# A change to a kernel

A Trainium2 kernel in raw Bass. Each change is traced through the code before it is run; then its result is given, and at the end why.

## The inputs

From the reference program:

~~~python
kernel_name = 'mk_decoder_preln_d1_seqx_r8_f0fbf6'
~~~

The reference program's inputs, by name, type and shape:

~~~text
x: float32 [4, 512, 128]
ctx_1024: float32 [4, 77, 128]
L0_attn_W_query: float32 [128, 128]
L0_attn_W_key: float32 [128, 128]
L0_attn_W_value: float32 [128, 128]
L0_xattn_fm_w: float32 [8, 8]
L0_xattn_fm_b: float32 [8]
L0_xattn_fc_w: float32 [128, 256]
L0_xattn_fc_b: float32 [128]
L0_ffn_Wqkv: float32 [6, 128, 3072]
L0_ffn_q_scale: float32 [6, 64]
L0_ffn_k_scale: float32 [6, 64]
L0_ffn_Wo: float32 [6, 1024, 128]
L0_ffn_ln_g: float32 [6, 128]
L0_ffn_ln_b: float32 [6, 128]
L0_ffn_W1: float32 [6, 128, 682]
L0_ffn_b1: float32 [6, 682]
L0_ffn_W2: float32 [6, 341, 128]
L0_ffn_b2: float32 [6, 128]
~~~

## The kernel

This version passes the check below. Parts that the changes do not touch are left out, as marked.

~~~python
from contextlib import ExitStack
import numpy as np
import concourse.bass as bass
from concourse import mybir
ALU = mybir.AluOpType
ACT = mybir.ActivationFunctionType
AX = mybir.AxisListType
F32 = mybir.dt.float32
F32R = mybir.dt.float32r
I32 = mybir.dt.int32
P = 128
D = 128
BATCH, SEQ = 4, 512
GPB = SEQ // P
DEPTH = 6
NIT = DEPTH * BATCH
HEADS, DH = 16, 64
INNER = HEADS * DH
# ... lines 19 to 22 left out
CTX = 77
XH, XE, XF = 16, 8, 16
ATT_SCALE = 1.0 / float(np.sqrt(128.0))
NEG = -1e30
RSQRT_MAGIC = float(0x5F3759DF)
LN_EPS = 1e-5
# ... lines 29 to 31 left out
def rotary_tables():
# ... lines 33 to 37 left out
    base = ((half + f(0.4 * DH)) / f(1.4 * DH)).astype(f)
    power = ((t - SEQ // 2) / f(WIN // 2)).astype(f)
    scale = np.power(base[None, :].astype(np.float64), power[:, None].astype(np.float64))
    cos, sin = np.cos(ang), np.sin(ang)
    kinds = []
    for s in (8.0 * scale, 1.0 / scale):
        kinds.append(np.concatenate([cos * s, cos * s], 1))
        kinds.append(np.concatenate([sin * s, -sin * s], 1))
    tab = np.stack(kinds, 1).astype(f)
    return np.ascontiguousarray(tab.reshape(GPB, P, 4, DH).transpose(1, 2, 0, 3))
def window_masks():
    m = np.zeros((2, P, 2, 64), np.float32)
    q = np.arange(WIN)[:, None]
    c = np.arange(WIN)[None, :]
    blk = np.concatenate([np.where(c >= q, 0.0, NEG), np.where(c <= q, 0.0, NEG)], 1)
    for first in range(2):
        for hp in range(2):
            for wpar in range(2):
                rows = slice(hp * 64 + wpar * 32, hp * 64 + wpar * 32 + 32)
                for half in range(2):
                    b = blk.copy()
                    if first and half == 0 and wpar == 0:
                        b[:, :WIN] = NEG
                    m[first, rows, half, :] = b
    return np.ascontiguousarray(m.reshape(2, P, P).transpose(1, 0, 2))
# ... lines 63 to 70 stand in the diff
    if isinstance(value, int) and value <= 0:
        return
    eng.wait_ge(semaphore, value)
def rsqrt_guess(v, y, w):
    return v.tensor_scalar(y.bitcast(I32), w.bitcast(I32), -0.5, RSQRT_MAGIC, ALU.mult, ALU.add)
def rsqrt_step(v, n, y, w, t):
    if n == 0:
        return v.scalar_tensor_tensor(out=t, in0=y, scalar=-0.5, in1=y, op0=ALU.mult, op1=ALU.mult)
    if n == 1:
        return v.tensor_tensor(t, t, w, ALU.mult)
    return v.scalar_tensor_tensor(out=y, in0=t, scalar=1.5, in1=y, op0=ALU.add, op1=ALU.mult)
def bcast(ap, axis, n):
    u = ap.unsqueeze(axis)
    shape = list(u.shape)
    shape[axis] = n
    return u.broadcast_to(shape)
def rows(dram, n):
    return bass.AP(tensor=dram.tensor, offset=dram.offset, ap=[[0, n]] + [list(x) for x in dram.ap])
def decoder(nc, a, out):
    with ExitStack() as ctx:
        def sb(name, shape, dt=F32):
            return ctx.enter_context(nc.sbuf_tensor(name, shape, dt))
        k = dict(
            bank=[ctx.enter_context(nc.psum_tensor(f"bank{i}", [P, 512], F32)) for i in range(8)],
# ... lines 95 to 101 stand in the diff
            mask=sb("mask", [P, 2, P]),
            w_hi=nc.dram_tensor("proj_w_high", [DEPTH, P, 3 * INNER], F32, kind="Internal").ap(),
            w_lo=nc.dram_tensor("proj_w_low", [DEPTH, P, 3 * INNER], F32, kind="Internal").ap(),
            rot=sb("rot", [P, DEPTH, 4, GPB * DH]),
        )
        with ExitStack() as part:
# ... lines 108 to 134 stand in the diff
    raw = sb("raw", [P, 3, INNER])
# ... lines 136 to 149 stand in the diff
    mqk = sb("mqk", [P, P])
    wvT = sb("wvT", [P, P])
    cx = sb("cx", [CTX, BATCH, D])
    cxs = sb("cxs", [CTX, D])
# ... lines 154 to 161 stand in the diff
    va = sb("va", [P, GPB, D])
    eq = sb("eq", [P, 2, SEQ])
    pa = sb("pa", [P, 2, SEQ])
    paT = sb("paT", [P, 2, SEQ])
# ... lines 166 to 184 stand in the diff
    s_pv, s_att = sem("pv_made"), sem("att_added")
# ... lines 186 to 223 stand in the diff
                    sp.dma_start(raw[:, c, :], a["L0_ffn_Wqkv"][layer, :, INNER * c:INNER * (c + 1)]).then_inc(s_raw[c], 16)
                for c in range(3):
                    sp.wait_ge(s_low, 3 * layer + (c + 1))
# ... lines 227 to 281 stand in the diff
                for i in range(GPB):
                    pe.matmul(bank[3 + i][:, 0:P * (i + 1)], qp[:, P * i:P * i + P], xnT[:, 0:P * (i + 1)],
                              start=True, stop=True).then_inc(s_sc, 1)
                pe.wait_ge(s_va, cnt(b, 1, 1))
                for i in range(GPB):
                    pe.wait_ge(s_pa, cnt(b, GPB, i + 1))
                    if i >= 2:
                        pe.wait_ge(s_paT, cnt(b, GPB, i - 1))
                    tb = bank[7] if i % 2 == 0 else bank[1]
                    for c in range(i + 1):
                        last = pe.transpose(tb[:, P * c:P * c + P], pa[:, i % 2, P * c:P * c + P], ident[:, :])
                    last.then_inc(s_paT_p, 1)
                    pe.wait_ge(s_paT, cnt(b, GPB, i + 1))
                    if i >= 2:
                        pe.wait_ge(s_att, cnt(b, GPB, i - 1))
                    for c in range(i + 1):
# ... lines 298 to 384 stand in the diff
                    if i >= 2:
                        act.wait_ge(s_paT_p, cnt(b, GPB, i - 1))
                    act.activation(pa[:, i % 2, 0:w], bank[3 + i][:, 0:w], ACT.Exp, bias=amax[:, i:i + 1],
                                   scale=ATT_SCALE, accum_out=asum[:, i:i + 1]).then_inc(s_pa, 1)
                    act.wait_ge(s_paT_p, cnt(b, GPB, i + 1))
                    if i >= 2:
# ... lines 391 to 429 stand in the diff
            def link(ins, wait=True):
                links[0] += 1
# ... lines 432 to 452 stand in the diff
                    link(dve.reciprocal(ainv[:, i:i + 1], asum[:, i:i + 1]))
# ... lines 454 to 470 stand in the diff
                        link(dve.tensor_reduce(xmax[:, n % 2, :], sc, AX.X, ALU.max))
                        if n >= 2:
                            dve.wait_ge(s_xp, cnt(b, N, n - 1))
                        dve.tensor_tensor(xd[:, n % 2, :].rearrange("p (h s) -> p h s", h=4), sc,
# ... lines 475 to 504 stand in the diff
        return part.enter_context(nc.sbuf_tensor(name, shape, dt))
    def sem(name):
        return part.enter_context(nc.semaphore(name))
    xT = sb("xT", [P, 2, SEQ + 1], F32R)
    xs = sb("xs", [P, 2, D])
    xs_part = sb("xs_part", [P, 2, 2, D], F32R)
    w_hi = sb("w_hi", [P, 3 * INNER], F32R)
    w_lo = sb("w_lo", [P, 3 * INNER], F32R)
    wo = sb("wo", [P, PAIRS, D])
    w1 = sb("w1", [P, 2 * FF])
    w2 = sb("w2", [P, 3, D])
    lng = sb("lng", [P, 1])
    lnb = sb("lnb", [P, 1])
    b1c = sb("b1c", [P, 6])
# ... lines 519 to 542 left out
    st = sb("st", [P, GPB, 6])
    mv = sb("mv", [P, GPB, 2])
    lw = sb("lw", [P, 3, GPB])
# ... lines 546 to 555 left out
    s = {key: sem(name) for key, name in names.items()}
# ... lines 557 to 573 left out
    shifted = [sem(f"values_shifted_{j}") for j in range(GPB)]
# ... lines 575 to 581 left out
        for it in range(FIRST_LOOP):
# ... lines 583 to 585 left out
        for it in (NIT, NIT + 1):
            body(it)
    with nc.Block() as block:
        @block.sync
        def _(sp):
            def load(layer, part_no):
                cols = slice(INNER * part_no, INNER * (part_no + 1))
                for dst, src in ((w_hi, k["w_hi"]), (w_lo, k["w_lo"])):
                    sp.dma_start(dst[:, cols].bitcast(F32), src[layer, :, cols]).then_inc(s[("wq_in", "wk_in", "wv_in")[part_no]], 16)
            def load_wo(layer):
                sp.dma_start(wo[:, :, :], w_d["Wo"][layer, :, :].rearrange("(c p) d -> p c d", p=P)).then_inc(s["wo_in"], 16)
            def load_ffn(layer):
                sp.dma_start(w1[:, :], w_d["W1"][layer, :, :]).then_inc(s["wf_in"], 16)
                w2_d = w_d["W2"][layer, :, :]
                sp.dma_start(w2[:, 0:2, :], w2_d[0:2 * P, :].rearrange("(c p) d -> p c d", p=P)).then_inc(s["wf_in"], 16)
                lo, m = FCH[2]
                sp.dma_start(w2[0:m, 2, :], w2_d[lo:lo + m, :]).then_inc(s["wf_in"], 16)
                col = lambda v, n: v.rearrange("(p o) -> p o", o=1)
                sp.dma_start(lng[:, :], col(w_d["ln_g"][layer, :], 1)).then_inc(s["wf_in"], 16)
                sp.dma_start(lnb[:, :], col(w_d["ln_b"][layer, :], 1)).then_inc(s["wf_in"], 16)
                b1 = w_d["b1"][layer, :]
                for n in range(2):
                    sp.dma_start(b1c[:, 3 * n:3 * n + 2],
                                 b1[FF * n:FF * n + 2 * P].rearrange("(c p) -> p c", p=P)).then_inc(s["wf_in"], 16)
                    sp.dma_start(b1c[0:m, 3 * n + 2:3 * n + 3], col(b1[FF * n + lo:FF * n + lo + m], 1)).then_inc(s["wf_in"], 16)
                sp.dma_start(w2[m:m + 1, 2, :], w_d["b2"][layer:layer + 1, :]).then_inc(s["wf_in"], 16)
            with nc.allow_non_contiguous_dma(reason="bias columns"):
# ... lines 613 to 616 left out
                def shift_values(it, j):
                    q = Step(it, j)
                    sp.wait_ge(s["v_r"], q.count(2, 0, 2))
                    if j > 0:
                        sp.dma_start(v_back[0:WIN, j, :], v_own[P - WIN:P, j - 1, :]).then_inc(shifted[j], 16)
                    sp.dma_start(v_back[WIN:P, j, :], v_own[0:P - WIN, j, :]).then_inc(shifted[j], 16)
                def layer_rows(layer):
                    g = BATCH * GPB * layer
                    for row in range(BATCH):
                        for j in range(GPB):
                            if layer > 0 and row == 1 and j == 0:
                                sp.wait_ge(s["wo_p"], g)
                                load_wo(layer)
                            shift_values(BATCH * layer + row, j)
                            if layer > 0 and row == 2 and j == 0:
                                sp.wait_ge(s["fadd"], BATCH * layer)
                                load_ffn(layer)
                layer_rows(0)
                for layer in range(1, DEPTH):
                    for n in range(3):
                        sp.wait_ge(s["proj"], NPROJ * (BATCH * GPB * layer - 1) + 2 * n + 2)
                        load(layer, n)
                    layer_rows(layer)
            sp.wait_ge(s["sum_r"], 1)
            sp.dma_start(out.rearrange("b (j p) d -> p (b j) d", p=P), skip[:, :, :]).then_inc(s["stored"], 16)
            sp.wait_ge(s["stored"], 16)
        @block.tensor
        def _(pe):
# ... lines 645 to 714 left out
            def scores(q, half):
# ... lines 716 to 735 left out
                last.then_inc(s["sc"], 1)
# ... lines 737 to 858 left out
        def _(act):
            def copy_x(q):
# ... lines 861 to 864 left out
                act.copy(xs_part[:, q.par(2), 0, :], stream[:, q.slot(2), :]).then_inc(s["xs_r"], 1)
            def shift_x(q):
# ... lines 867 to 871 left out
                src = bank[7][:, 0:2 * P].rearrange("p (n t) -> p n t", n=2)
                act.copy(xT[0:64, :, lo:lo + P], src[0:64])
                act.copy(xT[64:P, :, lo + 1:lo + 1 + P], src[64:P]).then_inc(s["xt_r"], 1)
            def store_qkT(q, n):
# ... lines 876 to 878 left out
                src = bank[2 + half][:, :].rearrange("p (c t) -> p c t", c=4)
                if kind == 0:
                    dst = qT[:, 4 * half:4 * half + 4, :]
                else:
                    lo = WIN + P * q.idx(-2)
                    dst = kT[:, 4 * half:4 * half + 4, lo:lo + P]
                act.copy(dst, src).then_inc(s["qkT_r"], 1)
# ... lines 886 to 895 left out
            def exponentials(q, half):
                act.wait_ge(s["dif"], q.count(2, -2, half + 1))
                need(act, s["pT_p"], q.count(2, -4, half + 1))
                act.activation(prob[:, q.par(-2), 512 * half:512 * half + 512], sdif[:, half, :],
                               ACT.Exp).then_inc(s["ex"], 1)
            def store_att(q, half):
                act.wait_ge(s["av"], q.count(2, -3, half + 1))
                need(act, s["aT_p"], q.count(2, -4, half + 1))
                act.copy(att[:, 512 * half:512 * half + 512], bank[6 if half == 0 else 4][:, :]).then_inc(s["av_r"], 1)
# ... lines 905 to 908 left out
            def store_values(q, n):
# ... lines 910 to 912 left out
                act.copy(v_own[:, q.idx(0), 512 * n:512 * n + 512], bank[n % 2][:, :]).then_inc(s["v_r"], 1)
            def ffn_job(q, n):
# ... lines 915 to 919 left out
                if n == 0:
                    act.copy(f_xT[0:64, 0:SEQ], bank[7][0:64, :])
                    act.copy(f_xT[64:P, 1:SEQ + 1], bank[7][64:P, :]).then_inc(s["f1"], 1)
                elif n == 1:
                    act.copy(f_x[:, :, :].rearrange("p j d -> p (j d)"), bank[7][:, :]).then_inc(s["f2"], 1)
                elif n == 2:
                    act.activation(f_nT[:, :], bank[7][:, :], ACT.Identity, bias=lnb[:, 0:1],
                                   scale=lng[:, 0:1]).then_inc(s["f4"], 1)
                elif n in (3, 5, 7):
                    c = (n - 3) // 2
                    m = FCH[c][1]
                    act.activation(f_h[0:m, c, :], bank[7][0:m, :], ACT.Gelu,
                                   bias=b1c[0:m, 3 + c:4 + c]).then_inc(s["fg"], 1)
                elif n < 9:
# ... lines 934 to 937 left out
                    act.activation(f_v[0:m, c % 2, :], bank[7][0:m, :], ACT.Identity,
                                   bias=b1c[0:m, c:c + 1]).then_inc(s["fv"], 1)
# ... lines 940 to 942 left out
            def copy_row(it):
# ... lines 944 to 946 left out
                act.copy(f_x[:, :, :], stream[:, bass.ds(((it - 2) % BATCH) * GPB, GPB), :]).then_inc(s["fx"], 1)
# ... lines 948 to 995 left out
        def _(pool):
            def normalise(q, kind):
# ... lines 998 to 1000 left out
                pool.tensor_tensor(x, x, bcast(nrm[:, q.par(-1), HEADS * kind:HEADS * (kind + 1)], 2, DH),
                                   ALU.mult).then_inc(s["qkn"], 1)
            def low_x(q):
# ... lines 1004 to 1006 left out
                pool.tensor_tensor(xs_part[:, q.par(1), 1, :], xs[:, q.par(1), :],
                                   xs_part[:, q.par(1), 0, :].bitcast(F32), ALU.subtract).then_inc(s["xlo"], 1)
            def ffn_product(q, c):
# ... lines 1010 to 1013 left out
                pool.tensor_tensor(f_h[0:m, c, :], f_h[0:m, c, :], f_v[0:m, c % 2, :], ALU.mult).then_inc(s["fh"], 1)
            def normalise_prob(q, half):
                pool.wait_ge(s["ps"], q.count(2, -2, half + 1))
                x = prob[:, q.par(-2), 512 * half:512 * half + 512].rearrange("p (c s) -> p c s", s=64)
                pool.tensor_tensor(x, x, bcast(pinv[:, half, :], 2, 64), ALU.mult).then_inc(s["pn"], 1)
            def rotate(q, kind):
                pool.wait_ge(s["ab"], q.count(4, 0, 2 * kind + 2))
                x = qk_c[:, q.par(0), kind, :]
                pool.tensor_tensor(x, x, qk_s[:, kind, :], ALU.add).then_inc(s["rotd"], 1)
# ... lines 1023 to 1049 left out
        def _(dve):
            links = [0]
            def link(ins):
                links[0] += 1
                ins.then_inc(s["link"], 1)
                return links[0]
            def linked(n):
                dve.wait_ge(s["link"], n)
            norm_link = [0]
            def norm_step(q, n):
# ... lines 1060 to 1071 left out
                ins = rsqrt_step(dve, (n - 2) % 3, y, w, ntmp[:, :])
                if n == 10:
                    ins.then_inc(s["nr"], 1)
                else:
                    norm_link[0] = link(ins)
            def score_mask(q, half):
                dve.wait_ge(s["sc"], q.count(2, -2, half + 1))
                need(dve, s["ex"], q.count(2, -3, half + 1))
                ins = dve.tensor_tensor(sdif[:, half, :].rearrange("p (c s) -> p c s", s=P),
                                        bank[4 + half][:, :].rearrange("p (c s) -> p c s", s=P),
                                        bcast(mask[:, 1 if q.idx(-2) == 0 else 0, :], 1, 4), ALU.add)
                ins.then_inc(s["sub"], 1)
# ... lines 1084 to 1087 left out
            def score_sub(q, half, after):
                linked(after)
                x = sdif[:, half, :].rearrange("p (c s) -> p c s", s=64)
                dve.tensor_tensor(x, x, bcast(smax[:, half, :], 2, 64), ALU.subtract).then_inc(s["dif"], 1)
# ... lines 1092 to 1095 left out
            def prob_inv(q, half, after):
                linked(after)
                need(dve, s["pn"], q.count(2, -3, half + 1))
                dve.reciprocal(pinv[:, half, :], psm[:, half, :]).then_inc(s["ps"], 1)
# ... lines 1100 to 1111 left out
            def sin_part(q, n):
# ... lines 1113 to 1116 left out
                dst = qk_s[:, kind, 512 * half:512 * half + 512].rearrange("p (h r d) -> p h r d", r=2, d=DH // 2)
# ... lines 1118 to 1169 left out
            def body(it):
                links[0] = 0
                for j in range(GPB):
# ... lines 1173 to 1190 left out
                    norm = ffn_norm(q)
# ... lines 1192 to 1227 left out
                    dve.sem_inc(s["link"], -links[0])
# ... lines 1229 to 1254 left out
~~~

## The check

Each version is built for the chip and then run in the instruction-level simulator with its race detector on. The run must end, and the outputs must be finite and agree with the reference within bounds. A version can fail by a data race, a semaphore race, a deadlock, NaN or inf, wrong values, a read of memory that it has not written, or a refusal by the build. The simulator fills memory that was never written with NaN and refuses most reads of bytes that still belong to an earlier tile. The race detector takes semaphore waits and drains, with what follows from them, as order. Queue order serves between TensorE's matmuls and transposes, except in the row-tile case below; on another engine it does not order a compute instruction's write after an earlier compute instruction's read, whatever the distance. It also counts as data races, when nothing orders them, two engines on one PSUM bank and 32-partition quadrant, reads included; two matmuls from different row tiles of one tiling mode into one bank and quadrant; and two Pool instructions in which different Q7 cores both read or both write the same 16 partitions, the cores being counted from each operand's start partition. A wait on an engine's compute instruction covers its earlier compute instructions. Most reads of SBUF or PSUM bytes last written under another tensor's name are refused, padding included.

## Change 1, to the kernel above

~~~diff
--- before.py
+++ after.py
@@ -63,8 +63,10 @@
 def causal_mask():
     q = np.arange(P)[:, None]
     return np.where(np.arange(P)[None, :] <= q, 0.0, NEG).astype(np.float32)
-def head_mask():
-    return (np.arange(P)[:, None] // XE == np.arange(XH)[None, :]).astype(np.float32)
+def feature_heads():
+    return ((np.arange(P)[:, None] % (4 * XF)) // XF == np.arange(4)[None, :]).astype(np.float32)
+def feature_signs():
+    return np.where(np.arange(P)[:, None] % XF < XE, 1.0, -1.0).astype(np.float32)
 def cnt(it, per, c):
     return it * per + c
 def need(eng, semaphore, value):
@@ -95,7 +97,8 @@
             table_d=nc.inline_tensor(rotary_tables(), "rotary_const").ap(),
             mask_d=nc.inline_tensor(window_masks(), "mask_const").ap(),
             causal_d=nc.inline_tensor(causal_mask(), "causal_const").ap(),
-            hmask_d=nc.inline_tensor(head_mask(), "head_const").ap(),
+            head_d=nc.inline_tensor(feature_heads(), "head_const").ap(),
+            sign_d=nc.inline_tensor(feature_signs(), "sign_const").ap(),
             stream=sb("stream", [P, BATCH * GPB, D]),
             skip=sb("skip", [P, BATCH * GPB, D]),
             ident=sb("ident", [P, P]),
@@ -108,27 +111,16 @@
             front(nc, part, a, k)
         with ExitStack() as part:
             stack(nc, part, a, k, out)
-def layer_norm_tiles(dve, link, src, st, mv, w, y, t, dst, last):
-    for j in range(GPB):
-        link(dve.bn_stats(st[:, j, :], src(j)), j == GPB - 1)
-    for j in range(GPB):
-        link(dve.bn_aggr(mv[:, j, :], st[:, j, :]), j == GPB - 1)
-    link(dve.tensor_scalar(w, mv[:, :, 1], LN_EPS, None, ALU.add))
-    link(rsqrt_guess(dve, y, w))
-    for _ in range(3):
-        for n in range(3):
-            link(rsqrt_step(dve, n, y, w, t))
-    for j in range(GPB):
-        ins = dve.tensor_scalar(dst(j), src(j), mv[:, j, 0:1], y[:, j:j + 1], ALU.subtract, ALU.mult)
-    last(ins)
 def front(nc, part, a, k):
     bank, stream, skip, ident, mask, rot = (k[n] for n in ("bank", "stream", "skip", "ident", "mask", "rot"))
     def sb(name, shape, dt=F32):
         return part.enter_context(nc.sbuf_tensor("front_" + name, shape, dt))
     def sem(name):
         return part.enter_context(nc.semaphore("front_" + name))
+    T = BATCH * GPB
     NJ = XH // 4
     CW = 4 * CTX
+    VW = 32
     table = sb("table", [P, 4, GPB * DH])
     qscl = sb("qscl", [P, DEPTH, DH])
     kscl = sb("kscl", [P, DEPTH, DH])
@@ -136,14 +128,16 @@
     high = sb("high", [P, 3, INNER], F32R)
     low = sb("low", [P, 3, INNER], F32R)
     causal = sb("causal", [P, P])
-    hmask = sb("hmask", [P, XH])
+    head_of = sb("head_of", [P, 4])
+    sign = sb("sign", [P, 1])
     fmb = sb("fmb", [P, 1])
-    fmbn = sb("fmbn", [P, 1])
+    fmbs = sb("fmbs", [P, 1])
     fmrow = sb("fmrow", [CTX, P])
     fcb = sb("fcb", [P, D])
     bd = sb("bd", [P, P])
-    fcw = sb("fcw", [P, 2, P])
-    fcT = sb("fcT", [P, 2, P])
+    bdx = sb("bdx", [P, 2, P])
+    fcw = sb("fcw", [P, NJ, 4, VW])
+    fcT = sb("fcT", [P, NJ, P])
     wq = sb("wq", [P, P])
     wk = sb("wk", [P, P])
     wv = sb("wv", [P, P])
@@ -154,8 +148,8 @@
     cxT = sb("cxT", [P, CTX])
     ek = sb("ek", [P, 2, CTX])
     zrow = sb("zrow", [CTX, P])
-    vx = sb("vx", [CTX, XH, XF])
-    kx = sb("kx", [P, 2, XH, CTX])
+    vx = sb("vx", [CTX, XH, VW])
+    kx = sb("kx", [P, 2, 4, CTX])
     xn = sb("xn", [P, GPB, D])
     xnT = sb("xnT", [P, SEQ])
     qp = sb("qp", [P, SEQ])
@@ -166,19 +160,18 @@
     xd = sb("xd", [P, 2, CW])
     xp = sb("xp", [P, 2, CW])
     xpT = sb("xpT", [CTX, 2, 512])
-    xon = sb("xon", [P, XH, XF])
-    xoT = sb("xoT", [P, 2, P])
-    st = sb("st", [P, GPB, 6])
-    mv = sb("mv", [P, GPB, 2])
-    lw = sb("lw", [P, 3, GPB])
+    xoT = sb("xoT", [P, NJ, P])
+    st = sb("st", [P, T, 6])
+    mv = sb("mv", [P, T, 2])
+    lw = sb("lw", [P, 3, T])
     amax = sb("amax", [P, GPB])
     asum = sb("asum", [P, GPB])
     ainv = sb("ainv", [P, GPB])
     xmax = sb("xmax", [P, 2, 4])
-    xsum = sb("xsum", [P, 2, XH])
-    xinv = sb("xinv", [P, XH])
-    s_x, s_w, s_zero, s_bd, s_id = sem("x_in"), sem("weights_in"), sem("bd_zeroed"), sem("bd_in"), sem("ident_made")
-    s_const, s_nb, s_prep, s_prepped = sem("const_ready"), sem("fmbn_ready"), sem("prep_made"), sem("prep_out")
+    xsum = sb("xsum", [P, 2, 4])
+    xinv = sb("xinv", [P, 2, 4])
+    s_x, s_w, s_zero, s_bd, s_id = sem("x_in"), sem("weights_in"), sem("edges_zeroed"), sem("bd_in"), sem("ident_made")
+    s_const, s_feat, s_prep, s_prepped = sem("const_ready"), sem("features_ready"), sem("prep_made"), sem("prep_out")
     s_xn, s_xnT_p, s_xnT = sem("xn_ready"), sem("xnT_made"), sem("xnT_ready")
     s_qp_p, s_qp, s_va_p, s_va = sem("qp_made"), sem("qp_ready"), sem("va_made"), sem("va_ready")
     s_sc, s_nm, s_pa, s_paT_p, s_paT = sem("scores_made"), sem("max_ready"), sem("p_ready"), sem("pT_made"), sem("pT_ready")
@@ -186,38 +179,33 @@
     s_cxs, s_cxT_p, s_cxT, s_zk, s_ek, s_zr, s_vx, s_kx = (
         sem(n) for n in ("cxs_ready", "cxT_made", "cxT_ready", "zk_made", "ek_ready", "zrow_ready", "vx_ready", "kx_ready"))
     s_zq, s_eq = sem("zq_made"), sem("eq_ready")
-    s_xs, s_xd, s_xp, s_xm, s_xpT_p, s_xpT = (
-        sem(n) for n in ("xscores_made", "xdiff_ready", "xp_ready", "xsum_ready", "xpT_made", "xpT_ready"))
-    s_xav, s_xon, s_xoT_p, s_xoT, s_fc, s_xadd = (
-        sem(n) for n in ("xav_made", "xon_ready", "xoT_made", "xoT_ready", "fc_made", "xatt_added"))
-    s_link = sem("dve_link")
+    s_xs, s_xd, s_xp, s_xi, s_xpn, s_xpT_p, s_xpT = (
+        sem(n) for n in ("xscores_made", "xdiff_ready", "xp_ready", "xinv_ready", "xp_normed", "xpT_made", "xpT_ready"))
+    s_xav, s_xoT, s_fc, s_xadd = (sem(n) for n in ("xav_made", "xoT_ready", "fc_made", "xatt_added"))
+    s_skip, s_link = sem("skip_ready"), sem("dve_link")
     s_raw = [sem(f"raw_in_{c}") for c in range(3)]
     s_wst = [sem(f"parts_stored_{c}") for c in range(3)]
     s_high, s_low = sem("high_ready"), sem("low_ready")
-    consts = [
+    fm_b = a["L0_xattn_fm_b"]
+    small = [
+        (wq[:, :], a["L0_attn_W_query"]), (wk[:, :], a["L0_attn_W_key"]), (wv[:, :], a["L0_attn_W_value"]),
+        (causal[:, :], k["causal_d"]), (head_of[:, :], k["head_d"]), (sign[:, :], k["sign_d"]),
+        (cx[:, :, :], a["ctx_1024"].rearrange("b s d -> s b d")),
+        (fcb[:, :], rows(a["L0_xattn_fc_b"], P)),
+        (fmrow[:, :], bass.AP(tensor=fm_b.tensor, offset=0, ap=[[0, CTX], [0, XH], [1, XE]])),
+        (fmb[:, :], bass.AP(tensor=fm_b.tensor, offset=0, ap=[[0, XH], [1, XE], [1, 1]])),
         (table[:, :, :].rearrange("p k (j d) -> p k j d", d=DH), k["table_d"]),
-        (mask[:, :, :], k["mask_d"]), (causal[:, :], k["causal_d"]), (hmask[:, :], k["hmask_d"]),
+        (mask[:, :, :], k["mask_d"]),
         (qscl[:, :, :], rows(a["L0_ffn_q_scale"], P)), (kscl[:, :, :], rows(a["L0_ffn_k_scale"], P)),
-        (wq[:, :], a["L0_attn_W_query"]), (wk[:, :], a["L0_attn_W_key"]), (wv[:, :], a["L0_attn_W_value"]),
-        (cx[:, :, :], a["ctx_1024"].rearrange("b s d -> s b d")),
-        (fcw[:, :, :], a["L0_xattn_fc_w"].rearrange("o (c f) -> o c f", c=2)),
-        (fcb[:, :], rows(a["L0_xattn_fc_b"], P)),
-        (fmrow[:, :], bass.AP(tensor=a["L0_xattn_fm_b"].tensor, offset=0, ap=[[0, CTX], [0, XH], [1, XE]])),
-        (fmb[:, :], bass.AP(tensor=a["L0_xattn_fm_b"].tensor, offset=0, ap=[[0, XH], [1, XE], [1, 1]])),
     ]
+    ALL_SMALL = 16 * (len(small) + NJ)
     x_d = a["x"].rearrange("b (j p) d -> p (b j) d", p=P)
+    N = GPB * NJ
     with nc.Block() as block:
         @block.sync
         def _(sp):
             for b in range(BATCH):
                 sp.dma_start(stream[:, GPB * b:GPB * (b + 1), :], x_d[:, GPB * b:GPB * (b + 1), :]).then_inc(s_x, 16)
-            for dst, src in consts[:7]:
-                sp.dma_start(dst, src).then_inc(s_w, 16)
-            sp.wait_ge(s_zero, 1)
-            with nc.allow_non_contiguous_dma(reason="8 x 8 transposed blocks"):
-                for h in range(XH):
-                    r = slice(XE * h, XE * h + XE)
-                    sp.dma_start(bd[r, r], a["L0_xattn_fm_w"].rearrange("e d -> d e")).then_inc(s_bd, 16)
             def split(layer):
                 for c in range(3):
                     need(sp, s_low, 3 * layer + (c - 2))
@@ -227,55 +215,65 @@
                     sp.dma_start(k["w_hi"][layer, :, INNER * c:INNER * (c + 1)], high[:, c, :].bitcast(F32)).then_inc(s_wst[c], 16)
                     sp.dma_start(k["w_lo"][layer, :, INNER * c:INNER * (c + 1)], low[:, c, :].bitcast(F32)).then_inc(s_wst[c], 16)
             split(0)
+            sp.wait_ge(s_zero, 3)
+            with nc.allow_non_contiguous_dma(reason="8 x 8 transposed blocks"):
+                for h in range(XH):
+                    r = slice(XE * h, XE * h + XE)
+                    sp.dma_start(bd[r, r], a["L0_xattn_fm_w"].rearrange("e d -> d e")).then_inc(s_bd, 16)
             with sp.Fori(1, DEPTH) as layer:
                 split(layer)
             for c in range(3):
                 sp.wait_ge(s_wst[c], 32 * DEPTH)
         @block.gpsimd
         def _(pool):
-            pool.memset(bd[:, :], 0.0).then_inc(s_zero, 1)
             pool.memset(ident[:, :], 0.0).then_inc(s_id, 1)
             pool.wait_ge(s_id, 1)
             pool.affine_select(out=ident[:, :], in_=ident[:, :], compare_op=ALU.not_equal, fill=1.0, base=0,
                                pattern=[[-1, P]], channel_multiplier=1).then_inc(s_id, 1)
-            pool.wait_ge(s_w, 16 * len(consts))
+            pool.memset(fcw[:, :, :, :], 0.0).then_inc(s_zero, 1)
+            pool.memset(bd[:, :], 0.0).then_inc(s_zero, 1)
+            pool.memset(vx[:, :, :], 0.0).then_inc(s_zero, 1)
+            def split(layer):
+                for c in range(3):
+                    pool.wait_ge(s_high, 3 * layer + (c + 1))
+                    pool.tensor_tensor(low[:, c, :], raw[:, c, :], high[:, c, :].bitcast(F32),
+                                       ALU.subtract).then_inc(s_low, 1)
+            split(0)
+            with pool.Fori(1, DEPTH) as layer:
+                split(layer)
+            pool.wait_ge(s_w, ALL_SMALL)
             for layer in range(DEPTH):
                 for n, scl in enumerate((qscl, kscl)):
                     pool.tensor_tensor(
                         rot[:, layer, 2 * n:2 * n + 2, :].rearrange("p k (j d) -> p (k j) d", d=DH),
                         table[:, 2 * n:2 * n + 2, :].rearrange("p k (j d) -> p (k j) d", d=DH),
                         bcast(scl[:, layer, :], 1, 2 * GPB), ALU.mult).then_inc(s_const, 1)
-            def split(layer):
-                for c in range(3):
-                    pool.wait_ge(s_raw[c], 16 * (layer + 1))
-                    need(pool, s_wst[c], 32 * layer)
-                    pool.nop(nofuse=True)
-                    pool.tensor_copy(high[:, c, :], raw[:, c, :]).then_inc(s_high, 1)
-                    pool.wait_ge(s_high, 3 * layer + (c + 1))
-                    pool.tensor_tensor(low[:, c, :], raw[:, c, :], high[:, c, :].bitcast(F32),
-                                       ALU.subtract).then_inc(s_low, 1)
-            split(0)
-            with pool.Fori(1, DEPTH) as layer:
-                split(layer)
+            with pool.Fori(0, BATCH) as b:
+                for n in range(N):
+                    pool.wait_ge(s_xi, cnt(b, N, n + 1))
+                    x = xp[:, n % 2, :].rearrange("p (h s) -> p h s", h=4)
+                    pool.tensor_tensor(x, x, bcast(xinv[:, n % 2, :], 2, CTX), ALU.mult).then_inc(s_xpn, 1)
+            pool.wait_ge(s_xadd, T)
+            pool.tensor_copy(skip[:, :, :], stream[:, :, :]).then_inc(s_skip, 1)
         @block.tensor
         def _(pe):
             pe.wait_ge(s_id, 2)
-            pe.wait_ge(s_w, 16 * len(consts))
+            pe.wait_ge(s_w, ALL_SMALL)
             pe.matmul(bank[0][:, 0:P], wq[:, :], wk[:, :], start=True, stop=True)
             pe.transpose(bank[0][:, P:2 * P], wv[:, :], ident[:, :])
-            pe.transpose(bank[0][:, 2 * P:3 * P], fcw[:, 0, :], ident[:, :])
-            pe.transpose(bank[0][:, 3 * P:4 * P], fcw[:, 1, :], ident[:, :]).then_inc(s_prep, 1)
-            pe.wait_ge(s_bd, 16 * XH)
+            for c in range(NJ):
+                last = pe.transpose(bank[2][:, P * c:P * c + P], fcw[:, c, :, :].rearrange("p h f -> p (h f)"), ident[:, :])
+            last.then_inc(s_prep, 1)
             pe.wait_ge(s_prepped, 1)
             with pe.Fori(0, BATCH) as b:
-                pe.wait_ge(s_xn, cnt(b, 3, 1))
+                pe.wait_ge(s_xn, cnt(b, 1, 1))
                 for j in range(GPB):
-                    last = pe.transpose(bank[0][:, P * j:P * j + P], xn[:, j, :], ident[:, :])
+                    last = pe.transpose(bank[1][:, P * j:P * j + P], xn[:, j, :], ident[:, :])
                 last.then_inc(s_xnT_p, 1)
-                pe.wait_ge(s_xnT, cnt(b, 2, 1))
-                pe.matmul(bank[1][:, :], mqk[:, :], xnT[:, :], start=True, stop=True).then_inc(s_qp_p, 1)
+                pe.wait_ge(s_xnT, cnt(b, 1, 1))
+                pe.matmul(bank[7][:, :], mqk[:, :], xnT[:, :], start=True, stop=True).then_inc(s_qp_p, 1)
                 for j in range(GPB):
-                    last = pe.matmul(bank[2][:, P * j:P * j + P], xnT[:, P * j:P * j + P], wvT[:, :],
+                    last = pe.matmul(bank[0][:, P * j:P * j + P], xnT[:, P * j:P * j + P], wvT[:, :],
                                      start=True, stop=True)
                 last.then_inc(s_va_p, 1)
                 pe.wait_ge(s_qp, cnt(b, 1, 1))
@@ -298,87 +296,88 @@
                         last = pe.matmul(bank[2 * (i % 2)][:, 0:P], paT[:, i % 2, P * c:P * c + P], va[:, c, :],
                                          start=(c == 0), stop=(c == i))
                     last.then_inc(s_pv, 1)
-                pe.wait_ge(s_att, cnt(b, GPB, GPB))
+                pe.wait_ge(s_att, cnt(b, GPB, GPB - 1))
+            pe.wait_ge(s_att, T)
+            pe.wait_ge(s_bd, 16 * XH)
+            pe.wait_ge(s_feat, 2)
+            with pe.Fori(0, BATCH) as b:
                 pe.wait_ge(s_cxs, cnt(b, 1, 1))
-                pe.transpose(bank[2][:, 0:CTX], cxs[:, :], ident[0:CTX, 0:CTX]).then_inc(s_cxT_p, 1)
+                pe.transpose(bank[3][:, 0:CTX], cxs[:, :], ident[0:CTX, 0:CTX]).then_inc(s_cxT_p, 1)
                 pe.wait_ge(s_cxT, cnt(b, 1, 1))
-                pe.matmul(bank[2][:, P:P + CTX], bd[:, :], cxT[:, :], start=True, stop=True)
-                pe.matmul(bank[2][0:CTX, 2 * P:3 * P], cxT[:, :], bd[:, :], start=True, stop=True).then_inc(s_zk, 1)
-                pe.wait_ge(s_xn, cnt(b, 3, 2))
+                for e in range(2):
+                    pe.matmul(bank[4][:, P * e:P * e + CTX], bdx[:, e, :], cxT[:, :], start=True, stop=True)
+                pe.matmul(bank[4][0:CTX, 2 * P:3 * P], cxT[:, :], bd[:, :], start=True, stop=True).then_inc(s_zk, 1)
+                pe.wait_ge(s_xn, cnt(b, 1, BATCH + 1))
                 for j in range(GPB):
                     last = pe.transpose(bank[0][:, P * j:P * j + P], xn[:, j, :], ident[:, :])
                 last.then_inc(s_xnT_p, 1)
-                pe.wait_ge(s_xnT, cnt(b, 2, 2))
-                pe.matmul(bank[1][:, :], bd[:, :], xnT[:, :], start=True, stop=True).then_inc(s_zq, 1)
-                pe.wait_ge(s_eq, cnt(b, 1, 1))
+                pe.wait_ge(s_xnT, cnt(b, 1, BATCH + 1))
+                for e in range(2):
+                    pe.matmul(bank[1 + e][:, :], bdx[:, e, :], xnT[:, :], start=True, stop=True).then_inc(s_zq, 1)
                 pe.wait_ge(s_kx, cnt(b, 1, 1))
                 pe.wait_ge(s_vx, cnt(b, 1, 1))
-                N = GPB * NJ
-                for n in range(N + 3):
+                for n in range(N + 4):
                     if n < N:
                         g, c = n // NJ, n % NJ
+                        pe.wait_ge(s_eq, cnt(b, 2, 1 + c // 2))
                         if n >= 2:
                             pe.wait_ge(s_xd, cnt(b, N, n - 1))
-                        sc = bank[3 + n % 2][:, 0:CW]
-                        for e in range(2):
-                            last = pe.matmul(sc, eq[:, e, P * g:P * g + P],
-                                             kx[:, e, 4 * c:4 * c + 4, :].rearrange("p h s -> p (h s)"),
-                                             start=(e == 0), stop=(e == 1))
-                        last.then_inc(s_xs, 1)
-                    if 1 <= n < N + 1:
-                        m = n - 1
-                        pe.wait_ge(s_xp, cnt(b, N, m + 1))
+                        r = slice(64 * (c % 2), 64 * (c % 2) + 64)
+                        pe.matmul(bank[3 + n % 2][:, 0:CW], eq[r, c // 2, P * g:P * g + P],
+                                  kx[r, c // 2, :, :].rearrange("p h s -> p (h s)"), start=True, stop=True).then_inc(s_xs, 1)
+                    if 2 <= n < N + 2:
+                        m = n - 2
+                        pe.wait_ge(s_xpn, cnt(b, N, m + 1))
                         if m >= 2:
                             pe.wait_ge(s_xpT, cnt(b, N, m - 1))
                         for h in range(4):
                             last = pe.transpose(bank[5 + m % 2][0:CTX, P * h:P * h + P],
                                                 xp[:, m % 2, CTX * h:CTX * h + CTX], ident[:, :])
                         last.then_inc(s_xpT_p, 1)
-                    if 2 <= n < N + 2:
-                        m = n - 2
+                    if 3 <= n < N + 3:
+                        m = n - 3
                         g, c = m // NJ, m % NJ
                         pe.wait_ge(s_xpT, cnt(b, N, m + 1))
                         if c == 0 and g > 0:
-                            pe.wait_ge(s_xon, cnt(b, GPB, g))
+                            pe.wait_ge(s_xoT, cnt(b, GPB, g))
                         for h in range(4):
-                            hh = 4 * c + h
-                            last = pe.matmul(bank[7][:, XF * hh:XF * hh + XF], xpT[:, m % 2, P * h:P * h + P],
-                                             vx[:, hh, :], start=True, stop=True)
+                            last = pe.matmul(bank[7][VW * h:VW * h + VW, P * c:P * c + P], vx[:, 4 * c + h, :],
+                                             xpT[:, m % 2, P * h:P * h + P], start=True, stop=True)
                         last.then_inc(s_xav, 1)
-                    if n >= 3 and (n - 3) % NJ == NJ - 1:
-                        g = (n - 3) // NJ
-                        pe.wait_ge(s_xon, cnt(b, GPB, g + 1))
-                        for c in range(2):
-                            last = pe.transpose(
-                                bank[1][:, P * c:P * c + P],
-                                xon[:, XH // 2 * c:XH // 2 * (c + 1), :].rearrange("p h f -> p (h f)"), ident[:, :])
-                        last.then_inc(s_xoT_p, 1)
+                    if n >= 4 and (n - 4) % NJ == NJ - 1:
+                        g = (n - 4) // NJ
                         pe.wait_ge(s_xoT, cnt(b, GPB, g + 1))
                         if g > 0:
                             pe.wait_ge(s_xadd, cnt(b, GPB, g))
-                        for c in range(2):
-                            last = pe.matmul(bank[2][:, 0:D], xoT[:, c, :], fcT[:, c, :], start=(c == 0), stop=(c == 1))
+                        for c in range(NJ):
+                            last = pe.matmul(bank[0][:, 0:D], xoT[:, c, :], fcT[:, c, :], start=(c == 0), stop=(c == NJ - 1))
                         last.then_inc(s_fc, 1)
                 pe.wait_ge(s_xadd, cnt(b, GPB, GPB))
         @block.scalar
         def _(act):
-            for dst, src in consts[7:]:
+            for dst, src in small:
                 act.dma_start(dst, src).then_inc(s_w, 16)
-            act.wait_ge(s_w, 16 * len(consts))
-            act.mul(fmbn[:, :], fmb[:, :], -1.0).then_inc(s_nb, 1)
+            act.wait_ge(s_zero, 1)
+            for c in range(NJ):
+                act.dma_start(fcw[:, c, :, 0:XF], a["L0_xattn_fc_w"][:, 4 * XF * c:4 * XF * (c + 1)].rearrange(
+                    "o (h f) -> o h f", f=XF)).then_inc(s_w, 16)
+            def round_weights(layer, c):
+                act.wait_ge(s_raw[c], 16 * (layer + 1))
+                need(act, s_wst[c], 32 * layer)
+                act.copy(high[:, c, :], raw[:, c, :]).then_inc(s_high, 1)
             act.wait_ge(s_prep, 1)
             act.copy(mqk[:, :], bank[0][:, 0:P])
             act.copy(wvT[:, :], bank[0][:, P:2 * P])
-            act.copy(fcT[:, :, :].rearrange("p c o -> p (c o)"), bank[0][:, 2 * P:4 * P]).then_inc(s_prepped, 1)
-            act.wait_ge(s_nb, 1)
+            act.copy(fcT[:, :, :].rearrange("p c o -> p (c o)"), bank[2][:, :]).then_inc(s_prepped, 1)
+            for c in range(3):
+                round_weights(0, c)
             with act.Fori(0, BATCH) as b:
-                act.wait_ge(s_xnT_p, cnt(b, 2, 1))
-                act.copy(xnT[:, :], bank[0][:, :]).then_inc(s_xnT, 1)
+                act.wait_ge(s_xnT_p, cnt(b, 1, 1))
+                act.copy(xnT[:, :], bank[1][:, :]).then_inc(s_xnT, 1)
                 act.wait_ge(s_qp_p, cnt(b, 1, 1))
-                act.copy(qp[:, :], bank[1][:, :]).then_inc(s_qp, 1)
+                act.copy(qp[:, :], bank[7][:, :]).then_inc(s_qp, 1)
                 act.wait_ge(s_va_p, cnt(b, 1, 1))
-                act.copy(va[:, :, :].rearrange("p j d -> p (j d)"), bank[2][:, :]).then_inc(s_va, 1)
-                act.copy(cxs[:, :], cx[:, b, :]).then_inc(s_cxs, 1)
+                act.copy(va[:, :, :].rearrange("p j d -> p (j d)"), bank[0][:, :]).then_inc(s_va, 1)
                 for i in range(GPB):
                     w = P * (i + 1)
                     act.wait_ge(s_nm, cnt(b, GPB, i + 1))
@@ -391,39 +390,53 @@
                         act.wait_ge(s_pv, cnt(b, GPB, i - 1))
                     tb = bank[7] if i % 2 == 0 else bank[1]
                     act.copy(paT[:, i % 2, 0:w], tb[:, 0:w]).then_inc(s_paT, 1)
+                for c in range(3):
+                    round_weights(b + 1, c)
+            for c in range(3):
+                round_weights(BATCH + 1, c)
+            act.wait_ge(s_w, ALL_SMALL)
+            act.wait_ge(s_bd, 16 * XH)
+            act.mul(fmbs[:, :], fmb[:, :], sign[:, 0:1]).then_inc(s_feat, 1)
+            for e in range(2):
+                last = act.copy(bdx[:, e, :].rearrange("p (h r i) -> p h r i", r=2, i=XE),
+                                bcast(bd[:, P // 2 * e:P // 2 * (e + 1)].rearrange("p (h i) -> p h i", i=XE), 2, 2))
+            last.then_inc(s_feat, 1)
+            act.wait_ge(s_feat, 2)
+            with act.Fori(0, BATCH) as b:
+                act.copy(cxs[:, :], cx[:, b, :]).then_inc(s_cxs, 1)
                 act.wait_ge(s_cxT_p, cnt(b, 1, 1))
-                act.copy(cxT[:, :], bank[2][:, 0:CTX]).then_inc(s_cxT, 1)
+                act.copy(cxT[:, :], bank[3][:, 0:CTX]).then_inc(s_cxT, 1)
                 act.wait_ge(s_zk, cnt(b, 1, 1))
-                act.activation(ek[:, 0, :], bank[2][:, P:P + CTX], ACT.Exp, bias=fmb[:, 0:1])
-                act.activation(ek[:, 1, :], bank[2][:, P:P + CTX], ACT.Exp, bias=fmbn[:, 0:1],
-                               scale=-1.0).then_inc(s_ek, 1)
+                act.activation(ek[:, :, :], bank[4][:, 0:2 * P].rearrange("p (e t) -> p e t", e=2)[:, :, 0:CTX], ACT.Exp,
+                               bias=fmbs[:, 0:1], scale=sign[:, 0:1]).then_inc(s_ek, 1)
                 act.wait_ge(s_zr, cnt(b, 1, 1))
                 z3 = zrow[:, :].rearrange("p (h e) -> p h e", e=XE)
                 act.activation(vx[:, :, 0:XE], z3, ACT.Exp)
                 act.activation(vx[:, :, XE:XF], z3, ACT.Exp, scale=-1.0).then_inc(s_vx, 1)
-                act.wait_ge(s_xnT_p, cnt(b, 2, 2))
+                act.wait_ge(s_xnT_p, cnt(b, 1, BATCH + 1))
                 act.copy(xnT[:, :], bank[0][:, :]).then_inc(s_xnT, 1)
-                act.wait_ge(s_zq, cnt(b, 1, 1))
-                act.activation(eq[:, 0, :], bank[1][:, :], ACT.Exp, bias=fmb[:, 0:1])
-                act.activation(eq[:, 1, :], bank[1][:, :], ACT.Exp, bias=fmbn[:, 0:1], scale=-1.0).then_inc(s_eq, 1)
-                N = GPB * NJ
-                for n in range(N + 3):
+                for e in range(2):
+                    act.wait_ge(s_zq, cnt(b, 2, e + 1))
+                    act.activation(eq[:, e, :], bank[1 + e][:, :], ACT.Exp, bias=fmbs[:, 0:1],
+                                   scale=sign[:, 0:1]).then_inc(s_eq, 1)
+                for n in range(N + 4):
                     if n < N:
                         act.wait_ge(s_xd, cnt(b, N, n + 1))
                         if n >= 2:
                             act.wait_ge(s_xpT_p, cnt(b, N, n - 1))
-                            act.wait_ge(s_xm, cnt(b, N, n - 1))
                         act.activation(xp[:, n % 2, :], xd[:, n % 2, :], ACT.Exp, scale=ATT_SCALE).then_inc(s_xp, 1)
-                    if 1 <= n < N + 1:
-                        m = n - 1
+                    if 2 <= n < N + 2:
+                        m = n - 2
                         act.wait_ge(s_xpT_p, cnt(b, N, m + 1))
                         if m >= 2:
                             act.wait_ge(s_xav, cnt(b, N, m - 1))
                         act.copy(xpT[:, m % 2, :], bank[5 + m % 2][0:CTX, :]).then_inc(s_xpT, 1)
-                    if n >= 3 and (n - 3) % NJ == NJ - 1:
-                        g = (n - 3) // NJ
-                        act.wait_ge(s_xoT_p, cnt(b, GPB, g + 1))
-                        act.copy(xoT[:, :, :].rearrange("p c o -> p (c o)"), bank[1][:, 0:2 * P]).then_inc(s_xoT, 1)
+                    if n >= 4 and (n - 4) % NJ == NJ - 1:
+                        g = (n - 4) // NJ
+                        act.wait_ge(s_xav, cnt(b, N, NJ * (g + 1)))
+                        if g > 0:
+                            act.wait_ge(s_fc, cnt(b, GPB, g))
+                        act.copy(xoT[:, :, :].rearrange("p c t -> p (c t)"), bank[7][:, :]).then_inc(s_xoT, 1)
         @block.vector
         def _(dve):
             links = [0]
@@ -432,21 +445,43 @@
                 ins.then_inc(s_link, 1)
                 if wait:
                     dve.wait_ge(s_link, links[0])
+            def drop_links():
+                dve.wait_ge(s_link, links[0])
+                dve.sem_inc(s_link, -links[0])
+                links[0] = 0
+            w, y, t = lw[:, 0, :], lw[:, 1, :], lw[:, 2, :]
+            def statistics():
+                for j in range(T):
+                    link(dve.bn_stats(st[:, j, :], stream[:, j, :]), j == T - 1)
+                for j in range(T):
+                    link(dve.bn_aggr(mv[:, j, :], st[:, j, :]), j == T - 1)
+                link(dve.tensor_scalar(w, mv[:, :, 1], LN_EPS, None, ALU.add))
+                link(rsqrt_guess(dve, y, w))
+                for _ in range(3):
+                    for n in range(3):
+                        link(rsqrt_step(dve, n, y, w, t))
+                drop_links()
+            def normalise_row(b, before):
+                need(dve, s_xnT_p, before)
+                dve.nop(nofuse=True)
+                for j in range(GPB):
+                    i = b * GPB + j
+                    last = dve.tensor_scalar(xn[:, j, :], stream[:, i, :], mv[:, i, 0:1], lw[:, 1, bass.ds(i, 1)],
+                                             ALU.subtract, ALU.mult)
+                last.then_inc(s_xn, 1)
             dve.wait_ge(s_x, 16 * BATCH)
-            dve.wait_ge(s_w, 16 * len(consts))
+            dve.wait_ge(s_w, ALL_SMALL)
+            statistics()
             with dve.Fori(0, BATCH) as b:
-                links[0] = 0
                 def tile(j):
                     return stream[:, b * GPB + j, :]
-                def norm(dst, signal):
-                    layer_norm_tiles(dve, link, tile, st, mv, lw[:, 0, :], lw[:, 1, :], lw[:, 2, :], dst, signal)
-                norm(lambda j: xn[:, j, :], lambda ins: ins.then_inc(s_xn, 1))
+                normalise_row(b, 0)
                 for i in range(GPB):
                     dve.wait_ge(s_sc, cnt(b, GPB, i + 1))
-                    w = P * (i + 1)
-                    diag = bank[3 + i][:, P * i:w]
+                    wide = P * (i + 1)
+                    diag = bank[3 + i][:, P * i:wide]
                     link(dve.tensor_tensor(diag, diag, causal[:, :], ALU.add))
-                    link(dve.tensor_reduce(amax[:, i:i + 1], bank[3 + i][:, 0:w], AX.X, ALU.max))
+                    link(dve.tensor_reduce(amax[:, i:i + 1], bank[3 + i][:, 0:wide], AX.X, ALU.max))
                     dve.tensor_scalar(amax[:, i:i + 1], amax[:, i:i + 1], -ATT_SCALE, None, ALU.mult).then_inc(s_nm, 1)
                 for i in range(GPB):
                     dve.wait_ge(s_pa, cnt(b, GPB, i + 1))
@@ -454,17 +489,20 @@
                     dve.wait_ge(s_pv, cnt(b, GPB, i + 1))
                     dve.scalar_tensor_tensor(out=tile(i), in0=bank[2 * (i % 2)][:, 0:P], scalar=ainv[:, i:i + 1],
                                              in1=tile(i), op0=ALU.mult, op1=ALU.add).then_inc(s_att, 1)
-                dve.wait_ge(s_att, cnt(b, GPB, GPB))
-                dve.nop(nofuse=True)
-                norm(lambda j: xn[:, j, :], lambda ins: ins.then_inc(s_xn, 1))
+                drop_links()
+            dve.wait_ge(s_att, T)
+            statistics()
+            with dve.Fori(0, BATCH) as b:
+                def tile(j):
+                    return stream[:, b * GPB + j, :]
+                normalise_row(b, 0)
                 dve.wait_ge(s_ek, cnt(b, 1, 1))
                 for e in range(2):
-                    last = dve.tensor_tensor(kx[:, e, :, :], bcast(ek[:, e, :], 1, XH), bcast(hmask[:, :], 2, CTX),
+                    last = dve.tensor_tensor(kx[:, e, :, :], bcast(ek[:, e, :], 1, 4), bcast(head_of[:, :], 2, CTX),
                                              ALU.mult)
                 last.then_inc(s_kx, 1)
-                dve.tensor_tensor(zrow[:, :], bank[2][0:CTX, 2 * P:3 * P], fmrow[:, :], ALU.add).then_inc(s_zr, 1)
-                N = GPB * NJ
-                for n in range(N + 4):
+                dve.tensor_tensor(zrow[:, :], bank[4][0:CTX, 2 * P:3 * P], fmrow[:, :], ALU.add).then_inc(s_zr, 1)
+                for n in range(N + 5):
                     if n < N:
                         dve.wait_ge(s_xs, cnt(b, N, n + 1))
                         sc = bank[3 + n % 2][:, 0:CW].rearrange("p (h s) -> p h s", h=4)
@@ -475,30 +513,23 @@
                                           bcast(xmax[:, n % 2, :], 2, CTX), ALU.subtract).then_inc(s_xd, 1)
                     if 1 <= n < N + 1:
                         m = n - 1
-                        g, c = m // NJ, m % NJ
                         dve.wait_ge(s_xp, cnt(b, N, m + 1))
-                        dve.tensor_reduce(xsum[:, g % 2, 4 * c:4 * c + 4],
-                                          xp[:, m % 2, :].rearrange("p (h s) -> p h s", h=4),
-                                          AX.X, ALU.add).then_inc(s_xm, 1)
-                    if n >= 2 and (n - 2) % NJ == NJ - 1 and n - 2 < N:
-                        g = (n - 2) // NJ
-                        dve.wait_ge(s_xm, cnt(b, N, NJ * (g + 1)))
-                        link(dve.reciprocal(xinv[:, :], xsum[:, g % 2, :]))
-                        dve.wait_ge(s_xav, cnt(b, N, NJ * (g + 1)))
-                        if g > 0:
-                            dve.wait_ge(s_xoT_p, cnt(b, GPB, g))
-                        dve.tensor_tensor(xon[:, :, :], bank[7][:, 0:XH * XF].rearrange("p (h f) -> p h f", h=XH),
-                                          bcast(xinv[:, :], 2, XF), ALU.mult).then_inc(s_xon, 1)
-                    if n >= 4 and (n - 4) % NJ == NJ - 1:
-                        g = (n - 4) // NJ
+                        link(dve.tensor_reduce(xsum[:, m % 2, :], xp[:, m % 2, :].rearrange("p (h s) -> p h s", h=4),
+                                               AX.X, ALU.add))
+                        if m >= 2:
+                            dve.wait_ge(s_xpn, cnt(b, N, m - 1))
+                        dve.reciprocal(xinv[:, m % 2, :], xsum[:, m % 2, :]).then_inc(s_xi, 1)
+                    if n >= 5 and (n - 5) % NJ == NJ - 1:
+                        g = (n - 5) // NJ
                         dve.wait_ge(s_fc, cnt(b, GPB, g + 1))
-                        link(dve.tensor_tensor(tile(g), bank[2][:, 0:D], tile(g), ALU.add))
+                        link(dve.tensor_tensor(tile(g), bank[0][:, 0:D], tile(g), ALU.add))
                         dve.tensor_tensor(tile(g), tile(g), fcb[:, :], ALU.add).then_inc(s_xadd, 1)
-                dve.wait_ge(s_xadd, cnt(b, GPB, GPB))
-                link(dve.tensor_copy(skip[:, bass.ds(b * GPB, GPB), :], stream[:, bass.ds(b * GPB, GPB), :]))
-                norm(tile, lambda ins: ins.then_inc(s_xn, 1))
-                dve.wait_ge(s_xn, cnt(b, 3, 3))
-                dve.sem_inc(s_link, -links[0])
+                drop_links()
+            dve.wait_ge(s_xadd, T)
+            statistics()
+            dve.wait_ge(s_skip, 1)
+            for j in range(T):
+                dve.tensor_scalar(stream[:, j, :], stream[:, j, :], mv[:, j, 0:1], y[:, j:j + 1], ALU.subtract, ALU.mult)
 def stack(nc, part, a, k, out):
     bank, stream, skip, ident, mask, rot = (k[n] for n in ("bank", "stream", "skip", "ident", "mask", "rot"))
     def sb(name, shape, dt=F32):
~~~

### Trace

1. Hunks in order.
 - Helpers: `head_mask` becomes `feature_heads` [128,4] and `feature_signs` [128,1]; `k` gets `head_d`, `sign_d`.
 - `layer_norm_tiles` goes.
 - Buffers: `bdx`, `fcw` [P,4,4,32], `fcT` [P,4,P], `vx` 32 wide, `kx` [P,2,4,77], `xoT` [P,4,P], `st`/`mv`/`lw` for T=16, `xsum`/`xinv` [P,2,4]; `xon` goes.
 - Semaphores: `s_feat`, `s_xi`, `s_xpn`, `s_skip` come; `s_nb`, `s_xm`, `s_xon`, `s_xoT_p` go.
 - SP: `bd` DMAs move behind `split(0)`. Pool: three memsets, the low part, `rot`, softmax normalisation, skip copy.
 - PE, ACT, DVE: one row loop becomes two. ACT rounds weights. DVE computes statistics for all tiles.

2. Startup: is there a cycle? Pool's `fcw` memset gives `s_zero`=1, and ACT then issues the four `fcw` loads. `small` has 14 entries, so `ALL_SMALL` = 16·18 = 288, exactly 14+4 DMAs. PE then makes `s_prep`, ACT gives `s_prepped`, then `round_weights(0, c)`. Pool's `split(0)` needs only that, and SP's `split(0)` needs Pool's `s_low`. SP's `s_zero` 3 comes from memsets ahead of Pool's split. No cycle.

3. Weight pipeline. ACT rounds layer 0, then b+1 = 1..4, then 5: six layers. `high[c]` is rewritten after `s_wst[c]` ≥ 32·layer, both stores of the previous layer. `low[c]` has no such wait on Pool, but `pool.wait_ge(s_high, 3 * layer + (c + 1))` follows ACT's wait. `raw[c]` is reloaded after `s_low` ≥ 3·layer+c−2, so Pool's read and ACT's earlier one are over. No partial DMA count can be mistaken, because the next increments are issued only later in this chain.

4. First loop, banks. Row b+1 transposes into bank 1, last read by ACT for i=3, and PE waited `s_paT`. `qp` goes to bank 7, read for i=2, same wait. `va` goes to bank 0, read by DVE for i=2: `pe.wait_ge(s_att, cnt(b, GPB, GPB - 1))` is 3 at b=0, which covers tiles 0..2. Bank 2 (i=3) is rewritten only at i=1 of the next row, after `s_xn`, which DVE raises behind the i=3 add. Ordered.

5. `need(dve, s_xnT_p, 0)` does nothing. Is `xn` overwritten too soon? DVE passed `s_sc` and `s_pv` of row b, both behind the PE transposes, and in loop two `s_fc`. Closed. `mv` and `lw` are rewritten after `s_att` ≥ 16, then `s_xadd` ≥ 16, which cover the earlier `tensor_scalar` reads.

6. Links. Each `drop_links` waits for all counted increments, subtracts them and sets `links[0]=0`, so loop bodies start at zero: loop one 4·2+4=12, loop two 16+16+4=36. Every trip returns the semaphore to 0.

7. Feature arithmetic. `bdx[:, e]` columns are h·16+r·8+i for heads 8e..8e+7. `fmb` on partition p is b[p%8], and `sign` is + for p%16<8. Exp(sign·z+sign·b) gives both halves. Chunk c uses e=c//2 and rows 64·(c%2), which are heads 4c..4c+3; `head_of` is (p%64)//16. Contracting 64 rows equals the old two-term sum. `ek` reads columns 0..76 and 128..204 of bank 4, both written. `s_feat` 2 and `s_bd` order these constants.

8. Row tiles: do rows 0..63 and 64..127 meet in one bank? n%2 equals c%2 since n=4g+c. Bank 3 gets only rows 0..63 scores and bank 4 only rows 64..127. Full-height writes to 3 and 4 at the row start are separated by `s_cxT` and `s_vx`; the latter lies behind DVE's `zrow` read via `s_zr`. Both tiles increment `s_xs`; the Trainium skill states that matmuls start and complete in program order even across row tiles, so n=1 cannot stand in for n=0.

9. AV. The output is `bank[7][32h:32h+32, 128c:...]`, K=77, M=32, start partitions 0/32/64/96: legal column tiles, one per quadrant. No group accumulates, so `start=True` clearing bits harms nothing. Four quadrants times four chunks fill the bank before `xoT` reads it. `vx` columns 16..31 are zero by the Pool memset, which `s_zero` 3 → `s_bd` orders before ACT and PE. `fcw` padding is zero as well, and the transposed layout (h f) matches `xoT`.

10. Softmax buffers, n=2. ACT rewrites `xp[0]` after `s_xpT_p` ≥ 1; PE's transpose waited for `s_xpn` 1, Pool for `s_xi` 1, DVE's reciprocal for the linked sum. So removal of `s_xm` is covered. DVE writes `xsum[0]` at m=2 after `s_xp` 3, behind the same chain. `xinv[0]` waits `s_xpn` 1. Middle n=8: `s_xpT_p` 7 covers m=6. Last trips: sum m=15 at n=16, transpose at n=17, AV at n=18, FC at n=19, add at n=20; the ranges 20 and 21 reach them.

11. Deadlock at the group edge, n=7. PE: score 7, transpose 5, then AV m=4 waits `s_xoT` 1. ACT at n=7: exp 7 needs transpose 5, copies `xpT` m=5 with AV 3 done at n=6, then `xoT`. PE proceeds with AV and FC 0; DVE adds at n=8. At n=11 ACT needs `s_fc` 1, long met. FC 1 needs `s_xadd` 1, from DVE's n=8. No circle. Bank 0 between rows is guarded by `s_xadd` at the row end.

12. Tail. Pool copies `skip` after `s_xadd` 16, and the in-place `tensor_scalar` follows `s_skip` 1. These last writes carry no increment or wait; the readers are in another `nc.Block()`, whose boundary code is not printed. No missing order is shown by the printed lines.

13. Operands. `mv[:, i, 0:1]` and `lw[:, 1, bass.ds(i, 1)]` are [P,1] fp32 scalars at register offsets, equal dtypes, in bounds for i≤15. `act.mul` with a [P,1] factor matches the per-partition scale that ScalarE takes. Pool touches only SBUF, always from partition 0. `kx` shrinks by 7392 bytes, more than the new buffers add, so space is safe.

14. Weighing: no certain fault. Residual doubt lies in the block boundary and the register-offset scalars. The riskiest new access is Pool's in-place write of `xp`, closed by `pool.wait_ge(s_xi, cnt(b, N, n + 1))` and by PE's `s_xpn` wait. The forecast is a pass.

Verdict before the run: it passes the check (chance of passing: 77 in 100).

### Result

The version passed the check.

## Why change 1 passed

A near version failed with a semaphore race:

~~~text
SemaphoreRace: PE (I-343) waits for semaphore $105 front_const_ready >= 13, which can be met by Activation (I-768) (incremented it to 1), Activation (I-770) (incremented it to 2), Pool (I-172) (incremented it to 3), Pool (I-173) (incremented it to 4), Pool (I-174) (incremented it to 5), Pool (I-175) (incremented it to 6), Pool (I-176) (incremented it to 7), Pool (I-177) (incremented it to 8), Pool (I-178) (incremented it to 9), Pool (I-179) (incremented it to 10), Pool (I-180) (incremented it to 11), Pool (I-181) (incremented it to 12), Pool (I-182) (incremented it to 13) and also by Activation (I-768) (incremented it to 1), Pool (I-172) (incremented it to 3), Pool (I-173) (incremented it to [cut]
~~~

From that version to this one:

~~~diff
--- before.py
+++ after.py
@@ -172,5 +172,5 @@
     xinv = sb("xinv", [P, 2, 4])
     s_x, s_w, s_zero, s_bd, s_id = sem("x_in"), sem("weights_in"), sem("edges_zeroed"), sem("bd_in"), sem("ident_made")
-    s_const, s_prep, s_prepped = sem("const_ready"), sem("prep_made"), sem("prep_out")
+    s_const, s_feat, s_prep, s_prepped = sem("const_ready"), sem("features_ready"), sem("prep_made"), sem("prep_out")
     s_xn, s_xnT_p, s_xnT = sem("xn_ready"), sem("xnT_made"), sem("xnT_ready")
     s_qp_p, s_qp, s_va_p, s_va = sem("qp_made"), sem("qp_ready"), sem("va_made"), sem("va_ready")
@@ -300,5 +300,5 @@
             pe.wait_ge(s_att, T)
             pe.wait_ge(s_bd, 16 * XH)
-            pe.wait_ge(s_const, 2 * DEPTH + 1)
+            pe.wait_ge(s_feat, 2)
             with pe.Fori(0, BATCH) as b:
                 pe.wait_ge(s_cxs, cnt(b, 1, 1))
@@ -397,10 +397,10 @@
             act.wait_ge(s_w, ALL_SMALL)
             act.wait_ge(s_bd, 16 * XH)
-            act.mul(fmbs[:, :], fmb[:, :], sign[:, 0:1]).then_inc(s_const, 1)
+            act.mul(fmbs[:, :], fmb[:, :], sign[:, 0:1]).then_inc(s_feat, 1)
             for e in range(2):
                 last = act.copy(bdx[:, e, :].rearrange("p (h r i) -> p h r i", r=2, i=XE),
                                 bcast(bd[:, P // 2 * e:P // 2 * (e + 1)].rearrange("p (h i) -> p h i", i=XE), 2, 2))
-            last.then_inc(s_const, 1)
-            act.wait_ge(s_const, 2 * DEPTH + 2)
+            last.then_inc(s_feat, 1)
+            act.wait_ge(s_feat, 2)
             with act.Fori(0, BATCH) as b:
                 act.copy(cxs[:, :], cx[:, b, :]).then_inc(s_cxs, 1)
~~~

The easiest place to break is the handoff of the feature constant `bdx` from ACT to PE. In this version both increments of `s_feat` come from ACT: `act.mul(...)` and the last `act.copy` into `bdx`. `pe.wait_ge(s_feat, 2)` therefore needs both, which is the full total, and no other engine can stand in for one.

The near version put these two increments on `s_const`, which Pool also raises 2·6 = 12 times while it builds `rot`. PE waited there for `2 * DEPTH + 1` = 13 out of a possible 14. The message lists Activation I-768 and I-770 plus eleven Pool instructions, I-172 to I-182, as one way to reach 13. The other set opens with I-768 followed directly by Pool I-172. It is cut, but it is likely I-768 plus all twelve Pool increments. That set lacks I-770, likely the last `bdx` copy, so PE could have passed this wait with `bdx` unfinished; its later `s_cxs` wait, behind ACT's wait for all 14, would still have held back the matmuls that read `bdx`. The fault reported is the ambiguous wait itself. Nothing orders Pool's `rot` products against ACT's feature work.

The rule behind the message, for increments of 1 of which the waiting engine knows none yet, as here: an increment that a wait did not count must be ordered after the wait or after the increments that it counted. Here `s_const` keeps only Pool's 12 increments, and no printed line waits on it. The reuse of `xp`, `xsum` and `xinv` is ordered by the `s_xi`, `s_xpn` and `s_xpT_p` chain.

On a chip. No chip run of this version is shown, and a pass in the simulator leaves that open.

The trace in hindsight. The forecast was right. Recounted: 14 + 4 loads give 288, the links come to 12 and 36 per trip, and `kx` shrinks by 7392 bytes. Step 7 touches the deciding place with "`s_feat` 2 and `s_bd` order these constants", but does not ask which engines raise the semaphore or whether 2 is the total. Steps 8 to 11 close the bank, buffer and deadlock risks with sound chains. Step 12 rested on unprinted block-boundary code. The pass settles for the check the two doubts named in step 14, that boundary and the register-offset scalars.

To carry over. When a change moves a producer to another engine or adds one to an existing semaphore, list every engine that increments it. Where unordered engines share it, check whether a wait below the full total can be met without the increment that the reader needs.
